# A change to a kernel

A Trainium2 kernel in raw Bass. Each change is traced through the code before it is run; then its result is given, and at the end why.

## The inputs

The reference program's inputs, by name, type and shape:

~~~text
x: float32 [3125, 256]
src: int32 [50000]
dst: int32 [50000]
edge_weight: float32 [50000]
node_vec1: float32 [3125, 1]
node_vec1_n2: float32 [3125, 1]
L0_gnn_weight: float32 [256, 256]
L0_gnn_bias: float32 [256]
L1_gnn_W1: float32 [256, 256]
L1_gnn_att_src1: float32 [4, 64]
L1_gnn_att_dst1: float32 [4, 64]
L1_gnn_b1: float32 [256]
L1_gnn_W2: float32 [256, 256]
L1_gnn_att_src2: float32 [1, 256]
L1_gnn_att_dst2: float32 [1, 256]
L1_gnn_b2: float32 [256]
L2_gnn_W_self: float32 [256, 256]
L2_gnn_W_neigh: float32 [256, 256]
L3_gnn_W: float32 [256, 256]
L3_gnn_att_src: float32 [4, 64]
L3_gnn_att_dst: float32 [4, 64]
L3_gnn_bias: float32 [256]
~~~

## The kernel

This version passes the check below. Parts that the changes do not touch are left out, as marked.

~~~python
import numpy as np
import concourse.bass as bass
from concourse import mybir
from contextlib import ExitStack
fp32 = mybir.dt.float32
bf16 = mybir.dt.bfloat16
i32 = mybir.dt.int32
u8 = mybir.dt.uint8
ALU = mybir.AluOpType
ACT = mybir.ActivationFunctionType
X = mybir.AxisListType.X
P = 128
# ... lines 13 to 18 left out
        self.engine, self.sem, self.n = engine, sem, 0
# ... lines 20 to 22 left out
    def link(self, instruction):
        self.step(instruction)
        self.engine.wait_ge(self.sem, self.n)
def gnn_kernel(nc, a, out):
    N, F = a["x"].shape
# ... lines 28 to 33 left out
    U = 8
    C = -(-(E + 1) // (P * U)) * U
    Q = C // QB
    EP = C * P
    CX = C + NT - 1
    CX = -(-CX // U) * U
# ... lines 40 to 48 left out
    GROUP = 8
    RING = 7
    PIECE = GROUP * P
    PN = C // GROUP
    assert PN % RING == 0 and E % P and Q * QB == C and POS_N % PIECES == 0 and PW <= 512 and PAD >= N and C % U == 0
# ... lines 54 to 56 left out
    one_hots = nc.dram_tensor("one_hots", (2, PN, P, PIECE), bf16, kind="Internal").ap()
# ... lines 58 to 60 left out
    def sb(stack, name, shape, dt):
        names[0] += 1
        return stack.enter_context(nc.sbuf_tensor(f"{name}_{names[0]}", shape, dt))
    def banks(stack, name, n):
        names[0] += 1
        return [stack.enter_context(nc.psum_tensor(f"{name}_{names[0]}_{i}", [P, 512], fp32)) for i in range(n)]
    def sem(stack, name):
        names[0] += 1
        s = stack.enter_context(nc.semaphore(f"{name}_{names[0]}"))
        stack.callback(lambda: nc.sync.sem_clear(s))
        return s
    with top:
# ... lines 73 to 78 left out
        gidx_d = sb(top, "gidx_d", [P, CX], fp32)
        gidx_s = sb(top, "gidx_s", [P, CX], fp32)
        local_d = sb(top, "local_d", [P, CX], fp32)
        local_s = sb(top, "local_s", [P, CX], fp32)
        w_s = sb(top, "w_s", [P, CX], fp32)
        tile_d = sb(top, "tile_d", [1, CX], i32)
        tile_s = sb(top, "tile_s", [1, CX], i32)
        begin_d = sb(top, "begin_d", [1, NT], i32)
        hot_tile = sb(top, "hot_tile", [NT, CX], bf16)
# ... lines 88 to 129 left out
        with ExitStack() as ph:
# ... lines 131 to 160 left out
            with ExitStack() as st, nc.Block() as block:
                ps = banks(st, "load", 1)
# ... lines 163 to 171 left out
                def _(sp):
# ... lines 173 to 182 left out
                    for b in range(QB):
                        n = min(Q, full - b * Q)
                        src = a["dst"]
                        sp.dma_start(order[0:n, b, :], bass.AP(src.tensor, src.offset + b * Q * P, [[P, n], [1, P + 1]])).then_inc(loaded, 16)
# ... lines 187 to 203 left out
            with ExitStack() as st, nc.Block() as block:
# ... lines 205 to 243 left out
                def _(pool):
                    with pool.If(pool.value_load(unsorted[0:1, 0:1], min_val=0, max_val=1)):
# ... lines 246 to 248 left out
                        with pool.Fori(0, COLS) as j:
                            pool.tensor_copy(i_slot[:, :], rank_di[:, bass.ds(j, 1)]).then_inc(staged, 1)
                            pool.tensor_copy(r_slot[:, :].unsqueeze(1), rec[:, bass.ds(j, 1), :]).then_inc(staged, 1)
                            pool.wait_ge(staged, 2 * j + 2)
                            pool.nop(nofuse=True)
                            pool.indirect_dma_start(out=records, out_offset=bass.IndirectOffsetOnAxis(ap=i_slot[:, :], axis=0),
                                                    in_=r_slot[:, :], in_offset=None).then_inc(sort_done, 16)
                            pool.wait_ge(sort_done, 16 * j + 16)
                        pool.sem_inc(scattered, 1)
                @block.vector
                def _(dve):
                    with dve.If(dve.value_load(unsorted[0:1, 0:1], min_val=0, max_val=1)):
# ... lines 261 to 269 left out
                        for n in range(KN):
# ... lines 271 to 273 left out
                            with dve.Fori(0, COLS) as j:
                                v.n = base + 3 * j
                                key = rows_f[:, 1, bass.ds(j, 1)]
                                v.link(dve.tensor_scalar(same[:, :], keys[:, :], key, None, ALU.is_lt, ALU.add,
                                                         accum_out=below[:, 0, bass.ds(j, 1)]))
                                v.link(dve.tensor_scalar(same[:, :], keys[:, :], key, None, ALU.is_equal))
                                v.link(dve.scalar_tensor_tensor(same[:, :], place_in[:, :], own_in[:, bass.ds(j, 1)], same[:, :],
                                                                ALU.is_lt, ALU.mult, accum_out=below[:, 1, bass.ds(j, 1)]))
                            v.n = base + 3 * COLS
                            dve.sem_inc(keys_used, 1)
# ... lines 284 to 286 left out
                        dve.sem_inc(ranked, 1)
# ... lines 288 to 291 left out
            with ExitStack() as st, nc.Block() as block:
                ps = banks(st, "edges", 6)
# ... lines 294 to 310 left out
                def _(sp):
# ... lines 312 to 319 left out
                    with nc.allow_non_contiguous_dma(reason="one value per chunk"):
# ... lines 321 to 325 left out
                        for b in range(QB):
                            n = Q if b < QB - 1 else Q - 1
                            at = b * Q + 1
                            sp.dma_start(next_first[0:n, b:b + 1],
                                         dst_padded.rearrange("(c p) -> c p", p=P)[at:at + n, 0:1]).then_inc(looked, 16)
                @block.vector
                def _(dve):
# ... lines 333 to 362 left out
                    for w in range(2):
                        v.link(dve.tensor_reduce(counts[:, w, :], hot_hi[w][:, :, :], X, ALU.add))
                    dve.sem_inc(counted, 1)
# ... lines 366 to 387 left out
                    dve.sem_inc(picks_made, 1)
                    for col, empty in ((gidx_d, 0.0), (local_d, -1.0), (gidx_s, 0.0), (local_s, -1.0), (w_s, 0.0), (tile_d, 0), (tile_s, 0)):
                        v.step(dve.memset(col[:, C:CX], empty))
                    v.link(dve.memset(hot_tile[:, C:CX], 0.0))
                    v.step(dve.tensor_copy(tile_d[:, C:C + NT - 1], iota[0:1, 1:NT]))
                    v.step(dve.tensor_copy(tile_s[:, C:C + NT - 1], iota[0:1, 1:NT]))
                    v.step(dve.tensor_scalar(hot_tile[:, C:C + NT - 1], iota[0:NT, 1:NT], part[0:NT, 0:1], None, ALU.is_equal))
                    v.link(dve.tensor_copy(hi_rep[:, 1, :], ps[4][:, 0:C]))
                    v.step(dve.tensor_scalar(hot_tile[:, 0:C], hi_rep[0:NT, 1, :], part[0:NT, 0:1], None, ALU.is_equal))
# ... lines 397 to 410 left out
                    dve.sem_inc(last_made, 1)
# ... lines 412 to 424 left out
                def _(pe):
                    pe.wait_ge(cast, 2)
                    for n, rows in enumerate((rows_f[:, 0, :], rows_f[:, 1, :], rows_w[:, :])):
                        for b in range(QB):
                            last = nc.tensor.transpose(ps[n][:, b * Q:(b + 1) * Q], rows[:, b * P:(b + 1) * P], ident[0:Q, 0:Q])
                        last.then_inc(turned, 1)
# ... lines 431 to 434 left out
                    for k in range(2):
                        for b in range(QB):
                            last = nc.tensor.matmul(ps[5][:, k * NT:(k + 1) * NT], rows_f[:, k, b * P:(b + 1) * P], begin_pick[:, 1, b, :],
                                                    start=(b == 0), stop=(b == QB - 1))
                    last.then_inc(picked, 1)
                    pe.wait_ge(last_made, 1)
                    for b in range(QB):
                        last = nc.tensor.transpose(ps[0][:, b * Q:(b + 1) * Q], last_rows[:, b, :], ident[0:Q, 0:Q])
                    last.then_inc(turned, 1)
            with ExitStack() as st, nc.Block() as block:
                ps = banks(st, "place", 4)
                hot = sb(st, "hot", [P, NT, C], bf16)
                place = sb(st, "place", [P, NT, C], fp32)
                before = sb(st, "before", [P, P], bf16)
# ... lines 449 to 477 left out
                def _(pe):
                    pe.wait_ge(const_made, 3)
                    pe.wait_ge(hot_made, 1)
                    flat = hot[:, :, :].rearrange("p t c -> p (t c)")
# ... lines 482 to 488 left out
                def _(dve):
                    v = Chain(dve, sv)
                    dve.tensor_copy(hot[:, :, :], hot_hi[0][:, :, :]).then_inc(hot_made, 1)
                    flat = place[:, :, :].rearrange("p t c -> p (t c)")
                    for n in range(PIECES):
# ... lines 494 to 499 left out
                        dve.sem_inc(placed, 1)
                    v.link(dve.tensor_tensor(place[:, :, :], place[:, :, :], hot[:, :, :], ALU.mult))
                    v.link(dve.tensor_reduce(rank[:, :], place[:, :, :].rearrange("p t c -> p c t"), X, ALU.add))
                    v.link(dve.tensor_copy(rank_i[:, :], rank[:, :]))
            with ExitStack() as st, nc.Block() as block:
# ... lines 505 to 508 left out
                hot = sb(st, "hot", [P, RING, PIECE], bf16)
# ... lines 510 to 522 left out
                ps_t = banks(st, "turn", 2)
                ps_h = banks(st, "prod", 2)
# ... lines 525 to 529 left out
                product = sem(st, "product")
# ... lines 531 to 533 left out
                TURNS = 2 * PN // RING
                @block.vector
                def _(dve):
                    v = Chain(dve, sv)
                    norm_statistics(v, stats, mv, var, rstd, shift, var_made, dev, dev_made)
                    for t in range(NT + 3):
# ... lines 540 to 544 left out
                        if 1 <= t <= NT:
                            u = t - 1
                            dve.wait_ge(turned, u + 1)
                            if u >= 2:
                                dve.wait_ge(product, u - 1)
                            dve.tensor_scalar(f_t[:, u % 2, :], ps_t[u % 2][:, 0:F], 0.0, None, ALU.max).then_inc(f_ready, 1)
                        if t >= 3:
                            u = t - 3
                            dve.wait_ge(product, u + 1)
# ... lines 554 to 557 left out
                    def one_hot(r):
                        dve.tensor_scalar(hot[:, r, :], low[:, r, :], part[:, 0:1], None, ALU.is_equal).then_inc(hot_made, 1)
# ... lines 560 to 562 left out
                    with dve.Fori(1, TURNS) as i:
# ... lines 564 to 568 left out
                def _(pe):
                    def turn(t):
# ... lines 571 to 573 left out
                        for k in range(K2):
                            last = nc.tensor.transpose(ps_t[t % 2][:, k * P:(k + 1) * P], normed[:, t % 3, k * P:(k + 1) * P], ident[:, :])
                        last.then_inc(turned, 1)
                    turn(0)
                    for t in range(NT):
                        if t + 1 < NT:
                            turn(t + 1)
# ... lines 581 to 583 left out
                        for k in range(K2):
                            last = nc.tensor.matmul(ps_h[t % 2][:, 0:F], f_t[:, t % 2, k * P:(k + 1) * P], W_sb[:, k, 0:F],
                                                    start=(k == 0), stop=(k == K2 - 1))
                        last.then_inc(product, 1)
                @block.sync
                def _(sp):
                    low_pieces = low_rows.rearrange("w (n e) -> (w n) e", e=PIECE)
                    hot_pieces = one_hots.rearrange("w n p e -> (w n) p e")
                    def load(n, r):
                        sp.dma_start(low[:, r, :], row_broadcast(low_pieces[bass.ds(n, 1), :].rearrange("o e -> (o e)"))).then_inc(low_in[r], 16)
                    def store(n, r):
                        sp.wait_ge(hot_made, n + 1)
                        sp.dma_start(hot_pieces[bass.ds(n, 1), :, :].rearrange("o p e -> p (o e)"), hot[:, r, :]).then_inc(hot_out[r], 16)
                    for r in range(RING):
                        load(r, r)
# ... lines 599 to 602 left out
                    with sp.Fori(0, TURNS - 1) as i:
                        for r in range(RING):
                            store(RING * i + r, r)
                            load(RING * i + r + RING, r)
# ... lines 607 to 613 left out
                def _(act):
                    def stage(s, c):
                        act.activation(i_slot[:, s:s + 1], rank_i[:, bass.ds(c, 1)], ACT.Copy).then_inc(staged, 1)
                        act.activation(r_slot[:, s:s + 1, :], record[:, bass.ds(c, 1), :], ACT.Copy).then_inc(staged, 1)
# ... lines 618 to 621 left out
                    with act.Fori(1, C // U) as i:
# ... lines 623 to 626 left out
                def _(pool):
                    with pool.Fori(0, C // U) as i:
                        for s in range(U):
                            pool.wait_ge(staged, 2 * U * i + 2 * s + 2)
                            pool.nop(nofuse=True)
                            pool.indirect_dma_start(out=records, out_offset=bass.IndirectOffsetOnAxis(ap=i_slot[:, s:s + 1], axis=0),
# ... lines 633 to 636 left out
            with ExitStack() as st, nc.Block() as block:
                ps = banks(st, "back", 5)
# ... lines 639 to 650 left out
                def _(pe):
                    pe.wait_ge(back, 16)
                    for k in range(3):
                        for b in range(QB):
                            last = nc.tensor.transpose(ps[k][:, b * Q:(b + 1) * Q], rec_rows[:, b, :, k], ident[0:Q, 0:Q])
                    last.then_inc(turned, 1)
                    for k in range(3):
                        for b in range(QB):
                            last = nc.tensor.matmul(ps[4][:, k * NT:(k + 1) * NT], rec_rows[:, b, :, k], begin_pick[:, 0, b, :],
                                                    start=(b == 0), stop=(b == QB - 1))
                    last.then_inc(picked, 1)
# ... lines 662 to 664 left out
                def _(dve):
# ... lines 666 to 673 left out
                    dve.sem_inc(hi_made, 1)
# ... lines 675 to 682 left out
        with ExitStack() as st, nc.Block() as block:
            ps = banks(st, "turn", 2)
            hot = sb(st, "hot", [P, 2, 4, P], fp32)
# ... lines 686 to 689 left out
            def _(dve):
                for n in range(0, NT - 1, 4):
                    u = n // 4 % 2
                    dve.tensor_tensor(hot[:, u, :, :], iota[:, :].unsqueeze(1).broadcast_to([P, 4, P]),
# ... lines 694 to 700 left out
            def _(pe):
                for n in range(0, NT - 1, 4):
# ... lines 703 to 706 left out
                    for k in range(4):
                        last = nc.tensor.transpose(ps[u][:, k * P:(k + 1) * P], hot[:, u, k, :], ident[:, :])
                    last.then_inc(turned, 1)
        h_sb = sb(top, "h_sb", [P, NT, F], fp32)
        alphas = sb(top, "alphas", [P, NT, 2 * H], fp32)
        edge_aux = sb(top, "edge_aux", [P, CX, AUX], fp32)
        def project(f_of, weights, attention, nh, put, n_puts, table, table_src, after=None):
            cols = len(weights) * F + 2 * nh
            with ExitStack() as st, nc.Block() as block:
# ... lines 716 to 727 left out
                ps_t = banks(st, "turn", 2)
                ps_h = banks(st, "prod", 2)
# ... lines 730 to 738 left out
                product = sem(st, "product")
# ... lines 740 to 749 left out
                    step = 5
                    for t in range(0, NT, step):
                        if after:
                            sp.wait_ge(finished, t + step)
                        else:
                            sp.wait_ge(taken, n_puts * (t + step))
                        sp.dma_start(table[t * P:(t + step) * P, :].rearrange("(t p) f -> p t f", p=P),
                                     table_src[:, t:t + step, :]).then_inc(stored, 16)
                    sp.wait_ge(stored, 16 * (NT // step))
                @block.tensor
                def _(pe):
                    def turn(t):
                        if t >= 2:
                            pe.wait_ge(f_ready, t - 1)
                        if f_of is None:
                            pe.wait_ge(norm_made, t + 1)
                        of = normed[:, t % RT, :] if f_of is None else f_of[:, t, :]
                        for k in range(K2):
                            last = nc.tensor.transpose(ps_t[t % 2][:, k * P:(k + 1) * P], of[:, k * P:(k + 1) * P], ident[:, :])
                        last.then_inc(turned, 1)
                    turn(0)
                    pe.wait_ge(loaded, 16 * (len(weights) + len(attention)))
                    pe.wait_ge(columns_made, 1)
                    for t in range(NT):
                        if t + 1 < NT:
                            turn(t + 1)
                        pe.wait_ge(f_ready, t + 1)
                        if t >= 2:
                            pe.wait_ge(taken, n_puts * (t - 1))
                        for k in range(K2):
                            last = nc.tensor.matmul(ps_h[t % 2][:, 0:cols], f_t[:, t % 2, k * P:(k + 1) * P], W_sb[:, k, 0:cols],
                                                    start=(k == 0), stop=(k == K2 - 1))
                        last.then_inc(product, 1)
                @block.vector
                def _(dve):
                    v = Chain(dve, sv)
                    if f_of is None:
                        norm_statistics(v, stats, mv, var, rstd, shift, var_made, dev, dev_made)
                        dve.sem_inc(scale_made, 1)
                    if attention:
                        dve.wait_ge(loaded, 16 * (len(weights) + len(attention)))
                        for k in range(K2):
                            for n in range(2):
                                v.step(dve.tensor_tensor(prod[:, n, :], W_sb[:, k, 0:F], vec[:, n, :], ALU.mult))
                            dve.wait_ge(sv, v.n)
                            for n in range(2):
                                v.step(dve.tensor_reduce(W_sb[:, k, F + n * nh:F + (n + 1) * nh],
                                                         prod[:, n, :].rearrange("p (h c) -> p h c", h=nh), X, ALU.add))
                            dve.wait_ge(sv, v.n)
                    dve.sem_inc(columns_made, 1)
                    LAG = 2
                    for t in range(NT + LAG):
                        if t < NT:
                            dve.wait_ge(turned, t + 1)
                            if t >= 2:
                                dve.wait_ge(product, t - 1)
                            dve.tensor_copy(f_t[:, t % 2, :], ps_t[t % 2][:, 0:F]).then_inc(f_ready, 1)
                        if after and t >= LAG:
                            dve.wait_ge(taken, n_puts * (t - LAG + 1))
                            after(v, t - LAG, best, left).then_inc(finished, 1)
                @block.scalar
                def _(act):
                    if f_of is None:
                        act.wait_ge(var_made, 1)
                        act.activation(dev[:, :], var[:, :], ACT.Sqrt).then_inc(dev_made, 1)
                        act.wait_ge(scale_made, 1)
                    lead = 0 if f_of is not None else RT - 1
                    for t in range(NT + lead):
                        if f_of is None and t < NT:
                            if t >= RT:
                                act.wait_ge(turned, t - RT + 1)
                            act.activation(normed[:, t % RT, :], x_sb[:, t, :], ACT.Relu, bias=shift[:, t:t + 1],
                                           scale=rstd[:, t:t + 1]).then_inc(norm_made, 1)
                        if t >= lead:
                            act.wait_ge(product, t - lead + 1)
                            put(act, t - lead, ps_h[(t - lead) % 2], taken)
        def split(v, parts, rest, table):
            dve = v.engine
            v.link(dve.tensor_copy(parts[:, 0, :, :], table))
            v.link(dve.tensor_tensor(rest[:, 0, :, :], table, parts[:, 0, :, :], ALU.subtract))
# ... lines 830 to 842 stand in the diff
                _, at = nc.values_load_multi_w_load_instructions(
                    begin_d[0:1, t0:t0 + n], engines=(engine,), min_val=0, max_val=C - 1,
                    skip_runtime_bounds_check_because="a place in the edge list, shifted")
                for k in range(n):
                    body(t0 + k, at[k])
        def look_up(nh, at_src, at_dst):
            W = NT * nh
            G = 4 if nh > 1 else GROUP
# ... lines 851 to 857 stand in the diff
                parts = sb(st, "parts", [P, 3, NT, nh], bf16)
                rest = sb(st, "rest", [P, 2, NT, nh], fp32)
                turned_parts = sb(st, "turned_parts", [NT, 3, nh, P], bf16)
# ... lines 861 to 866 stand in the diff
                picked = sb(st, "picked", [P, RING, G, nh, NT], fp32)
                beyond = sb(st, "beyond", [P, NT - 1, nh], fp32)
                ps_s = banks(st, "ps_s", DEPTH + 1)
                ps_d = banks(st, "ps_d", 2)
                ps_m = banks(st, "ps_m", 1)[0]
                src_in = [sem(st, f"src_in{r}") for r in range(RING)]
                dst_in = [sem(st, f"dst_in{r}") for r in range(RING)]
                src_product = sem(st, "src_product")
                dst_product = sem(st, "dst_product")
                begin_product = sem(st, "begin_product")
                turned = sem(st, "turned")
                split_made = sem(st, "split_made")
                tile_product = sem(st, "tile_product")
                met_made = sem(st, "met_made")
                met_in = sem(st, "met_in")
# ... lines 882 to 910 stand in the diff
                    dve.sem_inc(split_made, 1)
# ... lines 912 to 918 stand in the diff
                            dve.wait_ge(folded, k + 1)
                        else:
                            dve.wait_ge(masked, RING + k + 1)
                        dve.tensor_reduce(at_src[:, bass.ds(k * G, G), 0:nh], picked[:, at, :, :, 0:left], X, ALU.add).then_inc(src_summed, 1)
                    with dve.Fori(0, PN // RING) as i:
                        for n in range(RING * per_piece):
                            k = RING * per_piece * i + n
                            at = n % RING
                            dve.wait_ge(src_product, RING * per_piece + k + 1)
                            dve.wait_ge(src_summed, k + 1)
                            dve.tensor_tensor(
                                picked[:, at, :, :, :].rearrange("p c h t -> p c t h"),
# ... lines 931 to 949 stand in the diff
                if folds:
                    @block.gpsimd
                    def _(pool):
                        with pool.Fori(0, PN // RING) as i:
                            for n in range(RING * per_piece):
                                k = RING * per_piece * i + n
                                of = picked[:, n % RING, :, :, :]
                                pool.wait_ge(masked, RING + k + 1)
                                pool.tensor_tensor(of[:, :, :, 0:NT - left], of[:, :, :, 0:NT - left], of[:, :, :, left:NT], ALU.add).then_inc(folded, 1)
                @block.tensor
                def _(pe):
                    for h in range(nh):
                        last = nc.tensor.transpose(ps_m[0:NT, h * P:(h + 1) * P], alphas[:, :, nh + h], ident[:, :])
                    last.then_inc(turned, 1)
                    pe.wait_ge(split_made, 1)
                    for n in range(KD):
                        if n > DEPTH:
                            pe.wait_ge(met_made, n - DEPTH)
                        nc.tensor.matmul(ps_s[n % (DEPTH + 1)][:, 0:CX], turned_parts[:, n // nh, n % nh, :], hot_tile[:, :],
                                         start=True, stop=True).then_inc(tile_product, 1)
                    pe.wait_ge(met_made, KD)
                    pe.wait_ge(split_made, 2)
                    for t in range(NT - 1):
# ... lines 973 to 988 stand in the diff
                                at = n % (DEPTH + 1)
                                pe.wait_ge(masked, RING * per_piece * i + n + 1 + RING - DEPTH)
                                for g in range(G):
                                    for k in range(3):
# ... lines 993 to 998 stand in the diff
                ps = banks(st, "ps", 8)
                rows = sb(st, "rows", [Q, H * QB * P], fp32)
                run_f = sb(st, "run_f", [Q, H * QB * P], fp32)
                run_b = sb(st, "run_b", [Q, H * QB * P], fp32)
                ends = sb(st, "ends", [H, 2, C], fp32)
                carry = sb(st, "carry", [H, 2, C], fp32)
                top_src = sb(st, "top_src", [P, C, H], fp32)
                turned = sem(st, "turned")
                ran = sem(st, "ran")
                carried = sem(st, "carried")
                ready = sem(st, "ready")
                exped = sem(st, "exped")
                sv = sem(st, "dve_chain")
                def rows_v(tile):
                    return tile[:, 0:L].rearrange("q (h b p) -> q h b p", h=nh, p=P)
                @block.tensor
                def _(pe):
                    for h in range(nh):
                        for b in range(QB):
                            last = nc.tensor.transpose(ps[h][0:Q, b * P:(b + 1) * P], at_src[:, b * Q:(b + 1) * Q, h], ident[:, :])
                    last.then_inc(turned, 1)
                    pe.wait_ge(ran, 1)
                    for n, (tile, p) in enumerate(((run_f, P - 1), (run_b, 0))):
                        for b in range(QB):
                            last = nc.tensor.transpose(ps[4 + n][0:nh, b * Q:(b + 1) * Q], rows_v(tile)[:, :, b, p], ident[0:Q, 0:Q])
                    last.then_inc(turned, 1)
                    pe.wait_ge(carried, 1)
                    for n in range(2):
                        for b in range(QB):
                            last = nc.tensor.transpose(ps[6 + n][0:Q, b * nh:(b + 1) * nh], carry[0:nh, n, b * Q:(b + 1) * Q],
                                                       ident[0:nh, 0:nh])
                    last.then_inc(turned, 1)
                    pe.wait_ge(ran, 2)
                    for h in range(nh):
                        for b in range(QB):
                            last = nc.tensor.transpose(ps[h][:, b * Q:(b + 1) * Q], rows_v(run_f)[:, h, b, :], ident[0:Q, 0:Q])
                    last.then_inc(turned, 1)
                @block.vector
                def _(dve):
                    v = Chain(dve, sv)
                    def runs():
                        v.step(dve.tensor_tensor_scan(run_f[:, 0:L], reset_f[:, 0:L], rows[:, 0:L], -BIG, ALU.add, ALU.max))
                        v.link(dve.tensor_tensor_scan(run_b[:, 0:L][:, ::-1], reset_b[:, 0:L][:, ::-1], rows[:, 0:L][:, ::-1], -BIG,
                                                      ALU.add, ALU.max))
                    dve.wait_ge(turned, 1)
                    for h in range(nh):
                        v.step(dve.tensor_copy(rows[:, h * QB * P:(h + 1) * QB * P], ps[h][0:Q, 0:QB * P]))
                    dve.wait_ge(sv, v.n)
                    runs()
                    dve.sem_inc(ran, 1)
                    dve.wait_ge(turned, 2)
                    v.link(dve.tensor_tensor_scan(ends[0:nh, 0, :], gate_f[0:nh, :], ps[4][0:nh, 0:C], -BIG, ALU.add, ALU.max))
                    v.link(dve.tensor_tensor_scan(ends[0:nh, 1, ::-1], gate_b[0:nh, ::-1], ps[5][0:nh, 0:C][:, ::-1], -BIG, ALU.add, ALU.max))
                    v.step(dve.tensor_tensor(carry[0:nh, 0, 1:C], ends[0:nh, 0, 0:C - 1], join_f[0:nh, 1:C], ALU.add))
                    v.step(dve.memset(carry[0:nh, 0, 0:1], -BIG))
                    v.step(dve.tensor_tensor(carry[0:nh, 1, 0:C - 1], ends[0:nh, 1, 1:C], join_b[0:nh, 0:C - 1], ALU.add))
                    v.link(dve.memset(carry[0:nh, 1, C - 1:C], -BIG))
                    dve.sem_inc(carried, 1)
                    dve.wait_ge(turned, 3)
                    for n, p in ((0, 0), (1, P - 1)):
                        v.link(dve.tensor_tensor(rows_v(rows)[:, :, :, p], rows_v(rows)[:, :, :, p],
                                                 ps[6 + n][0:Q, 0:QB * nh].rearrange("q (b h) -> q h b", h=nh), ALU.max))
                    runs()
                    v.link(dve.tensor_tensor(run_f[:, 0:L], run_f[:, 0:L], run_b[:, 0:L], ALU.max))
                    dve.sem_inc(ran, 1)
                    dve.wait_ge(turned, 4)
                    for h in range(nh):
                        v.step(dve.tensor_copy(top_src[:, :, h], ps[h][:, 0:C]))
                    dve.wait_ge(sv, v.n)
                    s, d, m = at_src[:, :, 0:nh], at_dst[:, :, 0:nh], top_src[:, :, 0:nh]
                    v.step(dve.tensor_tensor(edge_aux[:, 0:C, nh:2 * nh], m, is_last[:, :].unsqueeze(2).broadcast_to([P, C, nh]), ALU.mult))
                    v.step(dve.tensor_copy(edge_aux[:, 0:C, 2 * nh], is_last[:, :]))
                    v.step(dve.memset(edge_aux[:, C:CX, :], 0.0))
                    v.link(dve.tensor_tensor(s, s, d, ALU.add))
                    v.link(dve.scalar_tensor_tensor(s, s, NEG_SLOPE, s, ALU.mult, ALU.max))
                    v.link(dve.tensor_tensor(d, m, d, ALU.add))
                    v.link(dve.scalar_tensor_tensor(d, d, NEG_SLOPE, d, ALU.mult, ALU.max))
                    v.link(dve.tensor_tensor(s, s, d, ALU.subtract))
                    dve.sem_inc(ready, 1)
                    dve.wait_ge(exped, 1)
                    for_begins(mybir.EngineType.DVE, lambda t, c: v.step(
                        dve.tensor_copy(edge_aux[:, C + t:C + t + 1, :], edge_aux[:, bass.ds(c, 1), :])))
# ... lines 1081 to 1085 left out
        def aggregate(acc, table, index, local, tiles, weight=None, nh=0, aux=None, n_aux=0):
            W = F + n_aux
            with ExitStack() as st, nc.Block() as block:
                ps = banks(st, "ps", U)
                weighted = weight is not None or nh > 0
                rows = sb(st, "rows", [P, U, F if weighted else W], fp32)
                msg = sb(st, "msg", [P, U, W], fp32) if weighted else rows
                hot = sb(st, "hot", [P, U, P], fp32)
                i_slot = sb(st, "i_slot", [P, U], i32)
                row_in, base = slot_done, 16 * slots_used[0]
                slots_used[0] += CX // U
# ... lines 1097 to 1099 left out
                product = sem(st, "product")
                added = sem(st, "added")
                aux_put = sem(st, "aux_put")
                row_used = msg_made if weighted else product
                iters = CX // U
                AHEAD = U // 2
                @block.scalar
                def _(act):
                    with act.Fori(0, iters) as i:
                        for s in range(U):
                            act.wait_ge(row_used, U * i + s + 1)
                            act.activation(i_slot[:, s:s + 1], index[:, bass.ds(U * i + s, 1)], ACT.Copy).then_inc(staged, 1)
                            if nh:
                                act.wait_ge(product, U * i + s + 1)
                                act.activation(msg[:, s:s + 1, F:W], aux[:, bass.ds(U * i + s, 1), 0:n_aux], ACT.Copy).then_inc(aux_put, 1)
                @block.gpsimd
                def _(pool):
                    with pool.Fori(0, iters) as i:
                        for s in range(U):
                            pool.wait_ge(staged, U * i + s + 1)
                            pool.nop(nofuse=True)
                            pool.indirect_dma_start(out=rows[:, s, 0:F], out_offset=None, in_=table,
                                                    in_offset=bass.IndirectOffsetOnAxis(ap=i_slot[:, s:s + 1], axis=0)).then_inc(row_in[s], 16)
                @block.vector
                def _(dve):
                    def prepare(c, s, turn):
                        dve.tensor_scalar(hot[:, s, :], iota[:, :], local[:, bass.ds(c, 1)], None, ALU.is_equal).then_inc(hot_made, 1)
                        if not weighted:
                            return
                        dve.wait_ge(row_in[s], base + 16 * turn + 16)
                        if nh > 1:
                            m = dve.tensor_tensor(msg[:, s, 0:F].rearrange("p (h c) -> p h c", h=nh),
                                                  rows[:, s, :].rearrange("p (h c) -> p h c", h=nh),
                                                  aux[:, bass.ds(c, 1), 0:nh].rearrange("p o h -> p h o").broadcast_to([P, nh, CH]), ALU.mult)
                        elif nh == 1:
                            m = dve.tensor_scalar(msg[:, s, 0:F], rows[:, s, :], aux[:, bass.ds(c, 1), 0:1].rearrange("p o h -> p (o h)"), None, ALU.mult)
                        else:
                            m = dve.tensor_scalar(msg[:, s, 0:F], rows[:, s, :], weight[:, bass.ds(c, 1)], None, ALU.mult)
                        m.then_inc(msg_made, 1)
                    def tiles_of(c):
                        _, values = nc.values_load_multi_w_load_instructions(
                            tiles[0:1, bass.ds(c, U)], engines=(mybir.EngineType.DVE,), min_val=0, max_val=NT - 1,
                            skip_runtime_bounds_check_because="a tile is a node's number shifted, or below NT by its place")
                        return values
                    def add(c, s, t):
                        dve.wait_ge(product, c + 1 + U)
                        dve.wait_ge(added, c + U)
                        dve.tensor_tensor(acc[:, bass.ds(t, 1), 0:W], acc[:, bass.ds(t, 1), 0:W], ps[s][:, 0:W].unsqueeze(1),
                                          ALU.add).then_inc(added, 1)
                    if n_aux and not nh:
                        dve.memset(rows[:, :, F:W], 1.0).then_inc(aux_put, 1)
                    dve.memset(hot[:, 0, 0:1], 0.0).then_inc(msg_made, U)
                    dve.memset(hot[:, 0, 1:2], 0.0).then_inc(product, U)
# ... lines 1153 to 1156 left out
                    with dve.Fori(0, iters - 1) as i:
                        at = tiles_of(U * i)
                        for s in range(U):
                            n = s + AHEAD
                            prepare(U * i + n, n % U, i + n // U)
                            add(U * i + s, s, at[s])
                    at = tiles_of(U * (iters - 1))
                    for s in range(U):
# ... lines 1165 to 1167 left out
                        add(c, s, at[s])
                @block.tensor
                def _(pe):
                    if n_aux and not nh:
                        pe.wait_ge(aux_put, 1)
                    with pe.Fori(0, iters) as i:
                        for s in range(U):
# ... lines 1175 to 1183 left out
                            nc.tensor.matmul(ps[s][:, 0:W], hot[:, s, :], msg[:, s, :], start=True, stop=True).then_inc(product, 1)
        def gat_combine(acc, nh, bias, finish, temps):
            ch = F // nh
            with ExitStack() as st, nc.Block() as block:
# ... lines 1188 to 1203 left out
                def _(dve):
# ... lines 1205 to 1217 left out
                    dve.sem_inc(ready, 1)
# ... lines 1219 to 1237 left out
        def put_h(act, t, bank, taken, nh):
            act.activation(h_sb[:, t, :], bank[:, 0:F], ACT.Copy).then_inc(taken, 1)
            act.activation(alphas[:, t, 0:2 * nh], bank[:, F:F + 2 * nh], ACT.Copy).then_inc(taken, 1)
        def attention_layer(table, nh, temps_scope, bias, finish):
            with ExitStack() as st:
                at_src = sb(st, "at_src", [P, C, nh], fp32)
                at_dst = sb(st, "at_dst", [P, C, nh], fp32)
                look_up(nh, at_src, at_dst)
                edge_softmax(nh, at_src, at_dst)
# ... lines 1247 to 1266 left out
        with ExitStack() as ls:
            project(None, [a["L1_gnn_W1"]], (a["L1_gnn_att_src1"], a["L1_gnn_att_dst1"]), H,
                    lambda act, t, bank, taken: put_h(act, t, bank, taken, H), 2, tables[1], h_sb)
            def finish_elu(v, act, dve, work, done):
# ... lines 1271 to 1273 left out
                else:
                    v.link(dve.tensor_scalar(h_sb[:, :, :], work[:, :, :], 0.0, None, ALU.min))
                    dve.sem_inc(done, 1)
# ... lines 1277 to 1289 left out
        with ExitStack() as ls:
            with ExitStack() as fs:
                neigh = sb(fs, "neigh", [P, NT, F], fp32)
                def put_both(act, t, bank, taken):
                    act.activation(h_sb[:, t, :], bank[:, 0:F], ACT.Copy).then_inc(taken, 1)
                    act.activation(neigh[:, t, :], bank[:, F:2 * F], ACT.Copy).then_inc(taken, 1)
# ... lines 1296 to 1348 left out
~~~

## The check

Each version is built for the chip and then run in the instruction-level simulator with its race detector on. The run must end, and the outputs must be finite and agree with the reference within bounds. A version can fail by a data race, a semaphore race, a deadlock, NaN or inf, wrong values, a read of memory that it has not written, or a refusal by the build. The simulator fills memory that was never written with NaN and refuses most reads of bytes that still belong to an earlier tile. The race detector takes semaphore waits and drains, with what follows from them, as order. Queue order serves between TensorE's matmuls and transposes, except in the row-tile case below; on another engine it does not order a compute instruction's write after an earlier compute instruction's read, whatever the distance. It also counts as data races, when nothing orders them, two engines on one PSUM bank and 32-partition quadrant, reads included; two matmuls from different row tiles of one tiling mode into one bank and quadrant; and two Pool instructions in which different Q7 cores both read or both write the same 16 partitions, the cores being counted from each operand's start partition. A wait on an engine's compute instruction covers its earlier compute instructions. Most reads of SBUF or PSUM bytes last written under another tensor's name are refused, padding included.

## Change 1, to the kernel above

~~~diff
--- before.py
+++ after.py
@@ -830,13 +830,6 @@
             v.link(dve.tensor_copy(parts[:, 1, :, :], rest[:, 0, :, :]))
             v.link(dve.tensor_tensor(rest[:, 1, :, :], rest[:, 0, :, :], parts[:, 1, :, :], ALU.subtract))
             v.link(dve.tensor_copy(parts[:, 2, :, :], rest[:, 1, :, :]))
-        def load_pieces(queue, which, hot, hot_in, product, per_piece, beside=lambda n, r: None):
-            with queue.Fori(0, PN // RING) as i:
-                for r in range(RING):
-                    n = RING * i + r
-                    queue.wait_ge(product, per_piece * (n + 1))
-                    queue.dma_start(hot[:, r, :], one_hots[which, bass.ds(n, 1), :, :].rearrange("o p e -> p (o e)")).then_inc(hot_in[r], 16)
-                    beside(n, r)
         def for_begins(engine, body):
             for t0 in range(0, NT - 1, 8):
                 n = min(8, NT - 1 - t0)
@@ -851,7 +844,7 @@
             per_piece = GROUP // G
             DEPTH = 4
             KD = 3 * nh
-            folds = nh > 1
+            folds = False
             left = NT - NT // 2 if folds else NT
             lag = 3 if folds else 1
             with ExitStack() as st, nc.Block() as block:
@@ -861,6 +854,7 @@
                 turned_rest = sb(st, "turned_rest", [NT, 2, nh, P], fp32)
                 turned_al = sb(st, "turned_al", [NT, nh, P], fp32)
                 met = sb(st, "met", [P, CX, 3, nh], bf16)
+                dst_parts = sb(st, "dst_parts", [P, C, KD], bf16)
                 met_piece = sb(st, "met_piece", [P, RING, GROUP, KD], bf16)
                 hot_s = sb(st, "hot_s", [P, RING, PIECE], bf16)
                 hot_d = sb(st, "hot_d", [P, RING, PIECE], bf16)
@@ -882,29 +876,45 @@
                 masked = sem(st, "masked")
                 folded = sem(st, "folded")
                 src_summed = sem(st, "src_summed")
-                dst_summed = sem(st, "dst_summed")
+                dst_taken = sem(st, "dst_taken")
                 sv = sem(st, "dve_chain")
-                def bank_d(r):
-                    return ps_d[r % 2][:, 0:GROUP * KD]
                 @block.sync
                 def _(sp):
-                    load_pieces(sp, 0, hot_s, src_in, src_product, per_piece)
+                    with sp.Fori(0, PN // RING) as i:
+                        for r in range(RING):
+                            n = RING * i + r
+                            sp.wait_ge(src_product, per_piece * (n + 1))
+                            sp.dma_start(hot_s[:, r, :], one_hots[0, bass.ds(n, 1), :, :].rearrange("o p e -> p (o e)")).then_inc(src_in[r], 16)
                 @block.scalar
                 def _(act):
                     for n in range(KD):
                         act.wait_ge(tile_product, n + 1)
                         act.activation(met[:, :, n // nh, n % nh], ps_s[n % (DEPTH + 1)][:, 0:CX], ACT.Copy).then_inc(met_made, 1)
                     act.wait_ge(met_made, KD)
-                    def put_met(n, r):
+                    def load(n, r):
+                        act.dma_start(hot_d[:, r, :], one_hots[1, bass.ds(n, 1), :, :].rearrange("o p e -> p (o e)")).then_inc(dst_in[r], 16)
                         act.activation(met_piece[:, r, :, :], met[:, bass.ds(n * GROUP, GROUP), :, :].rearrange("p c k h -> p c (k h)"),
                                        ACT.Copy).then_inc(met_in, 1)
-                    load_pieces(act, 1, hot_d, dst_in, dst_product, 1, put_met)
+                    def take(n, r):
+                        act.wait_ge(dst_product, n + 1)
+                        act.activation(dst_parts[:, bass.ds(n * GROUP, GROUP), :], ps_d[r % 2][:, 0:GROUP * KD].rearrange("p (c k) -> p c k", c=GROUP),
+                                       ACT.Copy).then_inc(dst_taken, 1)
+                    for r in range(RING - 1):
+                        load(r, r)
+                    with act.Fori(0, PN // RING - 1) as i:
+                        for r in range(RING):
+                            take(RING * i + r, r)
+                            load(RING * i + r + RING - 1, (r + RING - 1) % RING)
+                    for r in range(RING):
+                        take(PN - RING + r, r)
+                        if r == 0:
+                            load(PN - 1, RING - 1)
                 @block.vector
                 def _(dve):
                     v = Chain(dve, sv)
                     v.link(dve.memset(picked[:, 0, 0, 0, :], 0.0))
                     dve.sem_inc(src_product, RING * per_piece)
-                    dve.sem_inc(dst_product, RING)
+                    dve.sem_inc(dst_taken, 2)
                     dve.wait_ge(turned, 1)
                     v.link(dve.tensor_copy(turned_al[:, :, :].rearrange("t h p -> t (h p)"), ps_m[0:NT, 0:nh * P]))
                     split(v, turned_parts, turned_rest, turned_al[:, :, :])
@@ -912,7 +922,6 @@
                     split(v, parts, rest, alphas[:, :, 0:nh])
                     dve.sem_inc(split_made, 1)
                     dve.sem_inc(src_summed, RING)
-                    dve.sem_inc(dst_summed, RING)
                     dve.sem_inc(masked, RING)
                     def add_up(k, at):
                         if folds:
@@ -931,19 +940,14 @@
                                 ps_s[n % (DEPTH + 1)][:, 0:G * W].rearrange("p (c t h) -> p c t h", c=G, h=nh),
                                 hot_hi[0][:, :, bass.ds(k * G, G)].rearrange("p t c -> p c t").unsqueeze(3).broadcast_to([P, G, NT, nh]),
                                 ALU.mult).then_inc(masked, 1)
-                            if n % per_piece == 0:
-                                r = n // per_piece
-                                m = RING * i + r
-                                dve.wait_ge(dst_product, RING + m + 1)
-                                dve.tensor_reduce(at_dst[:, bass.ds(m * GROUP, GROUP), 0:nh],
-                                                  bank_d(r).rearrange("p (c k h) -> p c h k", c=GROUP, k=3), X, ALU.add).then_inc(dst_summed, 1)
                             if n >= lag:
                                 add_up(k - lag, (n - lag) % RING)
                         for n in range(RING * per_piece - lag, RING * per_piece):
                             add_up(RING * per_piece * i + n, n % RING)
                     dve.wait_ge(begin_product, 1)
                     v.link(dve.tensor_reduce(beyond[:, :, :], ps_m[:, 0:(NT - 1) * KD].rearrange("p (c k h) -> p c h k", k=3, h=nh), X, ALU.add))
-                    dve.wait_ge(dst_summed, RING + PN)
+                    dve.wait_ge(dst_taken, PN + 2)
+                    v.link(dve.tensor_reduce(at_dst[:, :, :], dst_parts[:, :, :].rearrange("p c (k h) -> p c h k", k=3), X, ALU.add))
                     for_begins(mybir.EngineType.DVE, lambda t, c: v.link(
                         dve.tensor_tensor(at_dst[:, bass.ds(c, 1), 0:nh], at_dst[:, bass.ds(c, 1), 0:nh], beyond[:, t:t + 1, :], ALU.add)))
                     dve.wait_ge(src_summed, RING + PN * per_piece)
@@ -973,16 +977,16 @@
                         last = nc.tensor.matmul(ps_m[:, t * KD:(t + 1) * KD], hot_begin[:, t, :],
                                                 met[:, C + t, :, :].rearrange("p k h -> p (k h)"), start=True, stop=True)
                     last.then_inc(begin_product, 1)
+                    def destinations(turn, r):
+                        pe.wait_ge(dst_in[r], 16 * turn + 16)
+                        pe.wait_ge(met_in, RING * turn + r + 1)
+                        pe.wait_ge(dst_taken, RING * turn + r + (2 if r == 0 else 1))
+                        for g in range(GROUP):
+                            last = nc.tensor.matmul(ps_d[r % 2][:, g * KD:(g + 1) * KD], hot_d[:, r, g * P:(g + 1) * P],
+                                                    met_piece[:, r, g, :], start=True, stop=True)
+                        last.then_inc(dst_product, 1)
                     with pe.Fori(0, PN // RING) as i:
                         for r in range(RING):
-                            m = RING * i + r
-                            pe.wait_ge(dst_in[r], 16 * i + 16)
-                            pe.wait_ge(dst_summed, m + RING)
-                            pe.wait_ge(met_in, m + 1)
-                            for g in range(GROUP):
-                                last = nc.tensor.matmul(bank_d(r)[:, g * KD:(g + 1) * KD], hot_d[:, r, g * P:(g + 1) * P],
-                                                        met_piece[:, r, g, :], start=True, stop=True)
-                            last.then_inc(dst_product, 1)
                             pe.wait_ge(src_in[r], 16 * i + 16)
                             for j in range(per_piece):
                                 n = per_piece * r + j
@@ -993,6 +997,7 @@
                                         last = nc.tensor.matmul(ps_s[at][:, g * W:(g + 1) * W], hot_s[:, r, (j * G + g) * P:(j * G + g + 1) * P],
                                                                 parts[:, k, :, :].rearrange("p t h -> p (t h)"), start=(k == 0), stop=(k == 2))
                                 last.then_inc(src_product, 1)
+                            destinations(i, r)
         def edge_softmax(nh, at_src, at_dst):
             L = nh * QB * P
             with ExitStack() as st, nc.Block() as block:
~~~

### Trace

**Step 1. The hunks in order.**
- `load_pieces` is removed; it used `product`, `hot_in`, `one_hots` and `beside`.
- `folds = False` makes `left = NT` and `lag = 1`, and the Pool block disappears.
- A new SBUF tensor `dst_parts` [P, C, KD] bf16 is added.
- `dst_summed` becomes `dst_taken`, and `bank_d` goes.
- SP loads `hot_s` inline, and ACT gets `load`, `take` and a prologue/loop/epilogue.
- On DVE, the preset `dst_product += RING` becomes `dst_taken += 2`, and the `dst_summed` preset goes.
- The per-piece DVE reduce of `ps_d` is removed. One reduce of `dst_parts` into `at_dst` stands after `dst_taken >= PN + 2`.
- On PE, the destination matmuls move after the source matmuls, into `destinations(i, r)`. Its waits are `dst_in`, `met_in` and `dst_taken`; the wait `pe.wait_ge(dst_summed, m + RING)` is gone.

**Step 2. SP loads.** The inline loop has the same text as the removed helper with `which=0`. Piece 0 waits `src_product >= per_piece`, which the preset of `RING * per_piece` meets. Piece 7 (slot 0) waits `8 * per_piece`, meaning source piece 0 is finished, so the slot is free.

**Step 3. ACT loads.** The prologue loads pieces 0..5. The loop at i=0, r=0 takes 0 and loads 6 into slot 6. At i=0, r=1 it takes 1 and loads 7 into slot (1+6)%7 = 0. Is slot 0 free? `act.wait_ge(dst_product, n + 1)` with n=1 asks for 2, so PE has finished pieces 0 and 1. The loop's last load is 7(PN/7-2)+6+6 = PN-2, and the epilogue loads PN-1. Takes run 0..PN-8, then PN-7..PN-1. Each happens once. `met_piece` follows the same slots and the same wait, and `met` is covered by `act.wait_ge(met_made, KD)`.

**Step 4. `ps_d` banks.** RING is 7, so slots 6 and 0 of consecutive turns both use bank 0. For m = 7*turn + r with r >= 2, the wait is m+1, preset 2, so takes up to m-2 are finished: the bank's previous piece. For r=0, m=7, the wait is 9, so takes 0..6 are finished, including piece 6. For r=1, m=8, the bank's previous piece is 5; the wait of 9 covers takes 0..6. At m=0 and m=1 both waits ask for 2, which the preset gives. ACT and PE never share a `ps_d` bank here.

**Step 5. Semaphore order of `dst_taken`.** Both DVE and ACT increment it. ACT's first increment needs `dst_product >= 1`, which needs PE past `dst_taken >= 2`, hence past the DVE preset. No wait can be met by a different mix.

**Step 6. Deadlock.** PE piece m needs load m, which ACT issues after take m-6, and needs take m-2 or, at r=0, m-1. PE finished those pieces earlier. The DVE loop now depends only on sources. No cycle appears.

**Step 7. `dst_parts` and `at_dst`.** Takes write 8 chunks each over all PN pieces, so C chunks are filled before `dst_taken >= PN + 2`. Input view p c h k reduces to [P, C, nh], matching `at_dst`. Rounding to bf16: each product picks a bf16 part by a one-hot, so little can be lost. ACT reads PSUM and writes SBUF, which is legal. The space total cannot be formed from the printed lines.

**Step 8. `folds = False`.** `add_up` waits `masked >= RING + k + 1` and reduces `0:left` = all NT. `picked` slot n%7 at k waits `src_summed >= k + 1`, so with preset 7 reduce k-7 is finished. The slots are safe, since RING*per_piece is a multiple of 7.

**Step 9. What did the removed PE wait also guard?** The source matmuls write `ps_s[at]`, `at = n % (DEPTH + 1)` = n % 5, with n restarting at 0 every Fori trip. Their remaining guard is `pe.wait_ge(masked, RING * per_piece * i + n + 1 + RING - DEPTH)`, that is masked >= k+4, preset 7. So DVE has masked source steps 0..k-4.

For nh > 1: G=4, per_piece=2, 14 steps a trip. At k=14 (n=0) bank 0 was last used by n=10, k=10 = k-4. The wait is 18, which is 11 real masks, 0..10. Steps n=1..3 are also at distance 4, and n=4 at 9. Guarded.

For nh = 1: G=GROUP=8, per_piece=1, 7 steps a trip. At i=1, n=0, k=7 the bank is 0. Its last user is n=5, k=5, at distance 2. The wait is masked >= 7+0+1+3 = 11, four real masks, steps 0..3. Step 5's DVE read is not covered. At n=1, k=8, bank 1 was used by k=6; the wait 12 covers 0..4. Not covered either.

**Step 10. Does another wait order it?** Before the change, PE at m=7 waited `dst_summed >= 14`, the reduce of piece 6. DVE issued that after mask 6, and a wait on an engine's compute instruction covers its earlier compute instructions, so masks 0..6 were finished. That wait is gone. The new `dst_taken` waits come from ACT, which waits only on `dst_product`, a PE count. `src_in[0] >= 32` comes through SP, which waits `src_product >= 8`, also PE. `dst_in` and `met_in` are ACT's. No path from DVE's mask of k=5 or 6 reaches PE before its writes at k=7 and 8.

The Trainium skill's PSUM page says the hardware does not arbitrate: TensorE writing and VectorE reading the same bank and quadrant together is an error, and semaphores must guard by bank. The write could also replace step 5's values before they are read.

**Step 11. Is nh = 1 reached?** The call of the second attention layer is left out. The printed branches (`G = 4 if nh > 1 else GROUP`, `elif nh == 1` in `aggregate`, the former `folds = nh > 1`) exist only for a layer with one head. A second trip needs PN >= 14; the line that sets `E`, on which `C` and PN rest, is left out.

**Step 12. Weighing.** The destination pipeline closes in every place. The one open fault is the reuse of `ps_s` banks over the loop's edge in the one-head layer, where the removed `dst_summed` wait had been the only order. An order-based detector should report it whatever the timing; wrong values would be secondary. The forecast is a data race between PE's write and DVE's read of a `ps_s` bank, with some doubt from the unseen call and size.

Verdict before the run: it fails with a data race (chance of passing: 9 in 100).

### Result

The version failed with a data race.

~~~text
PsumBankConflict: PSUM bank conflict (core 0): PE WRITE(ps_s_332_0) and the earlier DVE READ(ps_s_332_0) both use PSUM bank 0, partitions 0-31, and nothing orders them: the earlier instruction is DVE instruction #3433 and engine PE is only synchronized with DVE instructions through #3429.
Prior Instruction I-6808 : DVE TensorTensor out=[dt.float32@picked_330_set+1000:[[1400, 128], [1, 200]]] in=[dt.float32@ps_s_332_0_set:[[512, 128], [1, 200]], dt.uint8@hot_hi_6_set:R[DVE_tmp_6811][[9800, 128], [1, 8], [392, 25]]] op=AluOpType.mult  update:S[masked_357]++1
Current Instruction I-7094 :  PE Matmult wait:S[masked_357]>=R[PE_tmp_7091] out=[dt.float32@ps_s_332_0_set:[[512, 128], [1, 25]]] in=[dt.bfloat16@parts_320_set:[[75, 128], [1, 25]], dt.bfloat16@hot_s_328_set:[[7168, 128], [1, 128]]] start_tensor_calc=True stop_tensor_calc=False tile_size=(128, 128) tile_position=(0, 0) 
~~~

## Trying a fix

Step 9 found it. In DVE's `picked_330`, offset 1000 is slot 5, so #3433 is mask 5 on `ps_s_332_0`; PE is synchronized through #3429, mask 3. Across trips a bank returns after 7 % 5 = 2 steps, so the `masked` wait must cover that distance.

~~~diff
--- before.py
+++ after.py
@@ -992,5 +992,5 @@
                                 n = per_piece * r + j
                                 at = n % (DEPTH + 1)
-                                pe.wait_ge(masked, RING * per_piece * i + n + 1 + RING - DEPTH)
+                                pe.wait_ge(masked, RING * per_piece * i + n + 1 + RING - RING * per_piece % (DEPTH + 1))
                                 for g in range(G):
                                     for k in range(3):
~~~

With one head the wait becomes k + 6, so with the preset of 7 masks 0..k-2 are finished, covering bank reuse at distance 2. With 14 steps a trip the remainder is 4 and the wait is unchanged. Steps 0 and 1 ask for 6 and 7, which the preset meets. DVE masks wait on no later source step, so no cycle appears. The remaining risk is a fault in the later one-head code that the first report hid. Chance of passing: 88 in 100.

The patched version passed the check.

The run confirms the wait in the simulator; it was not run on a chip. The patch cures the fault, but orders more than needed. With one head, a bank returns after 2 steps only at `n` = 0 and 1; at `n` = 2 to 4 it returns after 7, and at 5 and 6 after 5. There the wait still asks for masks through k-2, where the earlier wait's masks through k-4 were enough.

## Why change 1 failed

The deciding rule is that two engines on one PSUM bank and quadrant need order, reads included; it stands in the check and on the Trainium skill's PSUM page. Before the change `pe.wait_ge(dst_summed, m + RING)` gave that order through DVE's earlier masks. A run on a chip can be harmed: such an overlap raises an error and mostly gives the reader wrong data.

The trace in hindsight. The forecast of the data race was right. Steps 9 and 10 decided it and hold on a recount: step 9 named the pair and the wait that falls short, step 10 the order that was removed.

Step 11 rested on left-out lines for the one-head call and for the `E` behind PN. The message settles both: `ps_s` is read as 8 chunks of 25 tiles with no head factor, and `hot_hi` has 392 columns, so PN is 49 and there are 7 trips. The second pair, steps 6 and 8 on bank 1, is not named by the message; the patched version's distance of 2 covers it too.

To carry over. When a change removes a wait or moves a block with its waits, recount each remaining wait for bank reuse across the loop's edge, where an index that restarts may return to a bank sooner than the bank count suggests, and for every head count that sets the trip length.
